# A change to a kernel

A Trainium2 kernel in raw Bass. Each change is traced through the code before it is run; then its result is given, and at the end why.

## The inputs

From the reference program:

~~~python
kernel_name = 'mk_gnn_ffn_d1_gnn_r8_1ee2d4'
~~~

The reference program's inputs, by name, type and shape:

~~~text
x: float32 [1250, 512]
src: int32 [41250]
dst: int32 [41250]
L0_gnn_wc: float32 [512, 512]
L0_gnn_wn: float32 [512, 512]
L0_gnn_bias: float32 [512]
L0_ffn_Wr: float32 [512, 8]
L0_ffn_br: float32 [8]
L0_ffn_W1: float32 [8, 512, 512]
L0_ffn_b1: float32 [8, 512]
L0_ffn_W2: float32 [8, 512, 512]
L0_ffn_b2: float32 [8, 512]
~~~

## The kernel

This version passes the check below. Parts that the changes do not touch are left out, as marked.

~~~python
import numpy as np
import concourse.bass as bass
from concourse import mybir
from contextlib import ExitStack
P = 128
H = 512
KC = H // P
N = 1250
E_EDGES = 41250
NEXP = 8
NT = -(-N // P)
LAST = N - (NT - 1) * P
NS = NT * P
# ... lines 14 to 22 left out
QN = 32
QB = P // QN
QC = QN * SB
ROW = H + 2
TOKT = (N - NEXP) // P + NEXP
SLOTS = TOKT * P
PAD_SRC, PAD_DST = 16384, 8192
N_PAD_EDGES = ETP * P - E_EDGES
EPS = 1e-5
# ... lines 32 to 39 stand in the diff
ACT_TILES_0 = [r for r in range(TPC) if r % 8]
BASE = [P * r // TPC - MARGIN for r in range(TPC)]
# ... lines 42 to 58 left out
T_EARLY = T_BASE + P
T_TRI = T_BASE + ETP
# ... lines 61 to 70 stand in the diff
    p = np.arange(P)
    t[:, T_ID:T_ID + P] = np.eye(P)
    t[:, T_TRI:T_TRI + P] = p[:, None] < p[None, :]
    t[:, T_IOTA:T_BASE] = np.arange(WC, dtype=np.float16).view(np.float32)
    t[:, T_SMALL:T_PAD] = np.arange(TOKT)
# ... lines 76 to 89 stand in the diff
    if not isinstance(n, int) or n > 0:
        eng.wait_ge(sem, n)
class Chain:
    def __init__(self, eng, sem, base=0):
        self.eng, self.sem, self.base, self.n = eng, sem, base, 0
    def mark(self, ins):
        self.n += 1
        ins.then_inc(self.sem, 1)
        return self.n
    def need(self, n):
        self.eng.wait_ge(self.sem, self.base + n)
    def link(self, ins):
        self.need(self.mark(ins))
def build(nc, x, src, dst, wc, wn, bias, Wr, br, W1, b1, W2, b2, tab, out):
    f32, bf16, f16, i32 = mybir.dt.float32, mybir.dt.bfloat16, mybir.dt.float16, mybir.dt.int32
    f32r = mybir.dt.float32r
    ALU, ACT, AX = mybir.AluOpType, mybir.ActivationFunctionType, mybir.AxisListType.X
# ... lines 107 to 109 left out
    with ctx:
        def sb(name, shape, dt):
            return ctx.enter_context(nc.sbuf_tensor(name, shape, dt))
# ... lines 113 to 141 left out
        X = xrow[:, :].rearrange("p (i c) -> p i c", i=NT)
        xT = sb("xT", [P, KC * P], f32)
        y_out = xrow[:, 0:H]
        b2_b = xrow[:, NT * ROW - NEXP * H:]
        hid = sb("hid", [P, H], f32)[:, :]
        xn = sb("xn", [P, H], f32)
        bias_b = sb("bias_b", [P, H], f32)
# ... lines 149 to 162 stand in the diff
        onesb = sb("onesb", [P, P], bf16)
        onesf = sb("onesf", [P, P], f32)
        r0 = W1_LATE * KC * H
        raw = w1_sb[:, r0:r0 + 2 * 3 * P].bitcast(i32).rearrange("p (a c) -> p a c", a=2)
# ... lines 167 to 184 left out
        rcount = sb("rcount", [P, 1], f32)
        stat2 = sb("stat2", [P, 6], f32)
# ... lines 187 to 203 stand in the diff
        tiles_to = sb("tiles_to", [P, NEXP], f32)
        first_slot = sb("first_slot", [P, NEXP], f32)
        past = carve(TOKT * NEXP).rearrange("p (j e) -> p j e", j=TOKT)
        exp_f = sb("exp_f", [P, TOKT], f32)
        exp_i = sb("exp_i", [P, TOKT], i32)
        exp_hot = carve(TOKT * NEXP).rearrange("p (j e) -> p j e", j=TOKT)
        b1_sel = sb("b1_sel", [P, TOKT, KC], f32)
        b1_col = sb("b1_col", [P, KC], f32)
# ... lines 212 to 223 stand in the diff
        bankT = pb("bankT", [P, H])
# ... lines 225 to 238 stand in the diff
            b1col_ready""".split()
        S = {n: sem(n) for n in names}
        x_loaded = [sem(f"x_loaded{i}") for i in range(NT)]
        wn_loaded = [sem(f"wn_loaded{c}") for c in range(KC)]
        edges_loaded = [sem(f"edges_loaded{c}") for c in range(3)]
        rows_got = [sem(f"rows_got{j}") for j in range(AHEAD)]
        def s(name):
            return S[name]
# ... lines 247 to 250 left out
        def _(sp):
# ... lines 252 to 256 left out
            def load_last_edges():
                full = (E_EDGES - 2 * P * P) // P
                at = (2 * P + full) * P
# ... lines 260 to 297 left out
            with sp.Else():
                sp.wait_ge(s("lhs_ready"), 3)
                sp.dma_start(wide_iota, tab[:, T_COLS:]).then_inc(s("wide_loaded"), 16)
                def store_beta(i):
                    sp.wait_ge(s("beta_whole"), i + 1)
                    sp.dma_start(beta_rows[bass.ds(i * P, P), :], whole_beta).then_inc(s("beta_stored"), 16)
# ... lines 304 to 308 left out
            for e in range(W2_LATE):
                if e == W2_LATE - 1:
                    sp.wait_ge(rows_got[AHEAD - 1], 16)
                sp.dma_start(w2v[:, e], W2[e].rearrange("(k p) n -> p k n", p=P)).then_inc(s("w2_loaded"), 16)
# ... lines 313 to 316 left out
        def _(pool):
            pool.memset(eps[:, :], EPS).then_inc(s("consts_ready"), 1)
# ... lines 319 to 330 stand in the diff
            last_node, last_beta = pool.to_reg(N - 1), pool.to_reg(NS - 1)
            pool.wait_ge(s("small_loaded"), 64)
            pool.wait_ge(s("alpha_added"), NT)
            with pool.Fori(0, NT) as i:
                pool.tensor_tensor(X[:, bass.ds(i, 1), 0:H].squeeze(1), X[:, bass.ds(i, 1), 0:H].squeeze(1),
                                   bias_b[:, :], ALU.add).then_inc(s("bias_added"), 1)
# ... lines 337 to 340 left out
            with pool.Else():
                pool.wait_ge(s("beta_stored"), 16 * NT)
                pool.wait_ge(s("slow_lists"), 2)
                def gather(t, h):
                    wait_for(pool, s("edge_summed"), t + h * ETP)
                    pool.tensor_copy(gather_col[:, :], gather_at[:, bass.ds(t, 1)]).then_inc(s("col_ready"), 1)
# ... lines 347 to 352 left out
                for h in range(2):
                    gather(0, h)
# ... lines 355 to 364 stand in the diff
                pool.indirect_dma_start(rows[:, j, :], None, node_rows,
                                        bass.IndirectOffsetOnAxis(ap=node_i[:, j:j + 1], axis=0),
# ... lines 367 to 378 left out
        def _(act):
            def bank_evac(c, q):
                nc.scalar.activation(chunk[:, :, q * QN:(q + 1) * QN],
                                     bankA[q][:, 0:QC].rearrange("p (d s) -> p s d", s=SB), ACT.Copy,
                                     accum_out=bank_sums[:, bass.ds(c * QB + q, 1)]).then_inc(s("bank_out"), 1)
# ... lines 384 to 412 left out
            def body(i, first=False, final=False):
                def bank(q):
# ... lines 415 to 472 left out
            def second_norm(i):
                act.wait_ge(s("var2_ready"), i + 1)
# ... lines 475 to 501 stand in the diff
            def xs_evac(j):
                act.wait_ge(s("xs_turned"), j + 1)
                nc.scalar.copy(xT[:, :], bankT[:, :]).then_inc(s("xs_out"), 1)
# ... lines 505 to 517 left out
        def _(dve):
# ... lines 519 to 525 left out
            def edge_parts(c0, c1):
                for c in range(c0, c1):
                    dve.wait_ge(edges_loaded[c], 16 * (4 if c == 2 else 2))
                at = slice(c0 * P, c1 * P)
                V.tensor_scalar(lane_i[:, at], raw[:, 0, at], P - 1, None, ALU.bitwise_and)
                return ch.mark(V.tensor_scalar(block_i[:, at], raw[:, 0, at], 7, None, ALU.arith_shift_right))
            def edge_floats(c0, c1, parts):
                ch.need(parts)
                at = slice(c0 * P, c1 * P)
                V.tensor_scalar(rawf[:, 0, at], lane_i[:, at], 0.5, None, ALU.add)
                V.scalar_tensor_tensor(rawf[:, 1, at], raw[:, 1, at], float(SB), block_i[:, at], ALU.mult,
                                       ALU.add).then_inc(s("edges_float"), 1)
            def keys(c0, c1):
                dve.wait_ge(s("edges_turned"), c1)
                end = min(c1 * P, ETP)
                if c0 == 0:
                    V.tensor_tensor(key[:, 0:P], bankC[:, 0:P], tabs[:, T_BASE:T_EARLY],
                                    ALU.subtract).then_inc(s("keys_out"), 1)
                else:
                    V.tensor_copy(key[:, P:ETP], bankC[:, 0:ETP - P]).then_inc(s("keys_out"), 1)
# ... lines 546 to 552 stand in the diff
            parts = edge_parts(0, 1)
            dve.wait_ge(s("std_ready"), 1)
            V.reciprocal(rstd[:, :], std[:, :]).then_inc(s("rstd_ready"), 1)
            dve.wait_ge(s("rstd_ready"), 1)
            V.tensor_scalar(xn[:, :], X[:, 0, 0:H], mv[:, 0:1], rstd[:, :], ALU.subtract,
                            ALU.mult).then_inc(s("xn_ready"), 1)
            edge_floats(0, 1, parts)
            dve.wait_ge(s("tables_loaded"), 16)
# ... lines 561 to 563 left out
            def add_alpha(i):
                dve.wait_ge(s("alpha_done"), i + 1)
                V.tensor_tensor(X[:, bass.ds(i, 1), 0:H].squeeze(1), X[:, bass.ds(i, 1), 0:H].squeeze(1),
                                bankC[:, :], ALU.add).then_inc(s("alpha_added"), 1)
            def body(i, first=False, second=False, final=False):
                on_act = ACT_TILES_0 if first else ACT_TILES
                late = 4 if first else 0
# ... lines 571 to 627 left out
            dve.wait_ge(s("bank_out"), NT * QB)
            ch.link(V.tensor_reduce(count[:, :], bank_sums[:, :], AX, ALU.max))
            V.tensor_scalar(checks[:, 1:2], count[:, :], float(ADJ_EXACT), None, ALU.is_ge).then_inc(s("sums_checked"), 1)
            dve.wait_ge(s("checks_summed"), 1)
            ch.link(V.tensor_reduce(flag_f[:, :], bankB[:, 0:2], AX, ALU.add))
            V.tensor_scalar(flag_i[:, :], flag_f[:, :], float(N_PAD_EDGES), None, ALU.subtract).then_inc(s("flag_ready"), 1)
            dve.wait_ge(s("b1_turned"), 1)
            V.tensor_copy(b1T[:, :], bankC[:, 0:NEXP * KC]).then_inc(s("b1_ready"), 1)
            def second_norm(i, ch):
                ch.link(V.bn_stats(stat2[:, :], part[:, :]))
                V.tensor_copy(taker[:, 0:1], stat2[:, 0:1])
                V.bn_aggr(mv2[:, 0:2], stat2[:, :]).then_inc(s("var2_ready"), 1)
                dve.wait_ge(s("std2_ready"), i + 1)
                ch.link(V.reciprocal(mv2[:, 1:2], std2[:, :]))
# ... lines 642 to 647 stand in the diff
                def graph_out(i, par):
                    c = Chain(dve, s("dve_fast"), i * 4)
                    Xi = X[:, bass.ds(i, 1), 0:H].squeeze(1)
                    dve.wait_ge(s("counts_done"), i + 1)
                    c.link(V.tensor_tensor(count[:, :], bankA[2 + par][:, 0:1], padding[:, bass.ds(i, 1)], ALU.add))
                    c.link(V.reciprocal(rcount[:, :], count[:, :]))
                    dve.wait_ge(s("sums_done"), i + 1)
                    wait_for(dve, s("x1_kept"), i)
                    dve.wait_ge(s("bias_added"), i + 1)
                    V.scalar_tensor_tensor(part[:, :], bankA[par][:, :], rcount[:, 0:1], Xi, ALU.mult, ALU.add).then_inc(s("x1_ready"), 1)
                    dve.wait_ge(s("x1_ready"), i + 1)
                    second_norm(i, c)
# ... lines 660 to 668 stand in the diff
                    wait_for(dve, s("beta_stored"), i * 16)
                    V.tensor_tensor(whole_beta, beta[:, 0, bass.ds(i, 1), :].squeeze(1),
                                    beta[:, 1, bass.ds(i, 1), :].squeeze(1), ALU.add).then_inc(s("beta_whole"), 1)
# ... lines 672 to 683 left out
                V.tensor_scalar(gather_at, dst_f, float(NS - 1), None, ALU.min).then_inc(s("slow_lists"), 1)
                dve.wait_ge(s("wide_loaded"), 16)
                for h in range(2):
# ... lines 687 to 697 left out
                    sums = [bankA[0], bankA[1], bankA[2], bankA[3], bankT]
                    for b in range(HB):
# ... lines 700 to 703 left out
                        V.scalar_tensor_tensor(X[:, i, 0:H], sums[b][:, :], rcount[:, 0:1], X[:, i, 0:H],
                                               ALU.mult, ALU.add).then_inc(s("slow_x1"), 1)
                dve.wait_ge(s("slow_x1"), NT)
                def block_norm(i):
                    wait_for(dve, s("x1_kept"), i)
                    wait_for(dve, s("xn2_ready"), i)
                    V.tensor_copy(part[:, :], X[:, bass.ds(i, 1), 0:H].squeeze(1)).then_inc(s("x1_ready"), 1)
# ... lines 711 to 766 stand in the diff
                                    tiles_to[:, :].unsqueeze(1).broadcast_to(ft), ALU.is_ge))
            ch.link(V.tensor_reduce(exp_f[:, :], past[:, :, :], AX, ALU.add))
            ch.link(V.tensor_scalar(exp_f[:, :], exp_f[:, :], float(NEXP - 1), None, ALU.min))
            V.tensor_copy(exp_i[:, :], exp_f[:, :]).then_inc(s("experts_ready"), 1)
            ch.link(V.tensor_tensor(exp_hot[:, :, :], iota8.unsqueeze(1).broadcast_to(ft),
                                    exp_f[:, :].unsqueeze(2).broadcast_to(ft), ALU.is_equal))
            dve.wait_ge(s("b1_ready"), 1)
# ... lines 774 to 780 left out
            def xs_norm(j):
                wait_for(dve, s("xs_turned"), j)
                r = rows[:, bass.ds(j, 1), :].squeeze(1)
                V.tensor_scalar(xn[:, :], r[:, 0:H], r[:, H:H + 1], r[:, H + 1:H + 2], ALU.subtract,
                                ALU.mult).then_inc(s("xs_ready"), 1)
            def h_evac(j):
                dve.wait_ge(s("h_done"), j + 1)
                V.tensor_copy(hid, bankB[:, :]).then_inc(s("h_out"), 1)
                wait_for(dve, s("hT_ready"), j)
                V.tensor_copy(b1_col[:, :], b1_sel[:, bass.ds(j, 1), :].squeeze(1)).then_inc(s("b1col_ready"), 1)
            def add_b2(j):
                e = dve.value_load(exp_i[0:1, bass.ds(j, 1)], min_val=0, max_val=NEXP - 1)
                r = rows[:, bass.ds(j, 1), 0:H].squeeze(1)
                V.scalar_tensor_tensor(r, b2_b[:, bass.ds(e * H, H)], gate_s[:, bass.ds(j, 1)], r, ALU.mult,
                                       ALU.add).then_inc(s("b2_added"), 1)
            def result(j):
# ... lines 797 to 799 left out
                r = rows[:, bass.ds(j, 1), :].squeeze(1)
# ... lines 801 to 813 stand in the diff
            dve.wait_ge(s("at_slots"), 2)
# ... lines 815 to 820 stand in the diff
                if first:
# ... lines 822 to 834 left out
            result(TOKT - 1)
# ... lines 836 to 844 stand in the diff
                if c0:
# ... lines 846 to 851 left out
            def turn(c, k):
                pe.wait_ge(s("bank_out"), (c + 1) * QB)
                wait_for(pe, s("turned_out"), c * ROUNDS + k)
                for b in range(k * TURN, min((k + 1) * TURN, SB)):
                    at = (b - k * TURN) * P
                    last = mm(bankR[:, at:at + P], chunk[:, b, :], diff[:, :], start=True, stop=True)
                last.then_inc(s("turned"), 1)
            def tiles(i, g, first, final):
                pe.wait_ge(s("hot_ready"), i * NG + (g + 1))
                pe.wait_ge(s("stairs_ready"), i * NG + (g + 1))
                for r in range(g * GRP, (g + 1) * GRP):
                    for c, q, k0, n, col in segments(r):
# ... lines 864 to 866 left out
                        if start:
                            if c == 1:
                                pe.wait_ge(s("bank_out"), i * QB + (q + 1))
                            elif not first:
                                pe.wait_ge(s("bank_out"), i * QB + (q + 1 - QB))
                        last = mm(bankA[q][:, col:col + n], ring[:, r, 0:P], ring[:, r, P + k0:P + k0 + n],
                                  start=start, stop=True, skip_group_check=True)
                last.then_inc(s("tiles_done"), 1)
# ... lines 875 to 881 stand in the diff
                    last = nc.tensor.transpose(bankT[:, c * P:(c + 1) * P], xn[:, c * P:(c + 1) * P], ident)
# ... lines 883 to 889 stand in the diff
                pe.wait_ge(s("xT_ready"), i + 1)
# ... lines 891 to 944 left out
            mm(bankB[:, 0:2], onesf[:, :], checks[:, :], start=True, stop=True).then_inc(s("checks_summed"), 1)
# ... lines 946 to 951 left out
            def second_turn(i):
                pe.wait_ge(s("xn2_ready"), i + 1)
                for c in range(KC):
                    last = nc.tensor.transpose(bankT[:, c * P:(c + 1) * P], xn[:, c * P:(c + 1) * P], ident)
# ... lines 956 to 970 stand in the diff
                    last.then_inc(s("counts_done"), 1)
# ... lines 972 to 990 stand in the diff
                    pe.wait_ge(s("got_rows"), (t + 1) * 16)
                    pe.wait_ge(s("wide_ready"), t + 1)
                    for b in range(HB):
                        hot_b = wide_hot[:, b * P:(b + 1) * P]
                        mm(acc[b][:, :], hot_b, got_row, start=first, stop=True, skip_group_check=True)
                        last = mm(bankB[:, b:b + 1], hot_b, onesf[:, 0:1], start=first and b == 0, stop=True,
                                  skip_group_check=True)
                    last.then_inc(s("edge_summed"), 1)
                for h in range(2):
                    if h:
                        pe.wait_ge(s("slow_x1"), HB)
                    edge(h * ETP, first=True)
# ... lines 1003 to 1032 stand in the diff
                    last = nc.tensor.transpose(bankT[:, c * P:(c + 1) * P], xn[:, c * P:(c + 1) * P], ident)
                last.then_inc(s("xs_turned"), 1)
# ... lines 1035 to 1056 left out
            pe.wait_ge(s("experts_ready"), 1)
            xs_turn(0)
            pe.wait_ge(s("w1_loaded"), 16 * NEXP)
# ... lines 1060 to 1066 stand in the diff
            pe.wait_ge(s("w2_loaded"), 16 * NEXP)
            down(0)
# ... lines 1069 to 1096 left out
~~~

## The check

Each version is built for the chip and then run in the instruction-level simulator with its race detector on. The run must end, and the outputs must be finite and agree with the reference within bounds. A version can fail by a data race, a semaphore race, a deadlock, NaN or inf, wrong values, a read of memory that it has not written, or a refusal by the build. The simulator fills memory that was never written with NaN and refuses most reads of bytes that still belong to an earlier tile.

## Change 1, to the kernel above

~~~diff
--- before.py
+++ after.py
@@ -32,8 +32,9 @@
 HB = NT // 2
 TURN = 4
 ROUNDS = -(-SB // TURN)
-NPAY = 6
-POOL_HOTS = 3
+NPAY = 4
+EARLY = NT - 4
+GATE_SCALE = 8192.0
 AHEAD = 4
 ADJ_EXACT = 2048
 ACT_TILES = [r for r in range(TPC) if (r + 1) * 20 // TPC > r * 20 // TPC]
@@ -61,10 +62,11 @@
 T_SMALL = T_TRI + P
 T_PAD = T_SMALL + TOKT
 T_PAY = T_PAD + NT
-T_PLACE = T_PAY + NT * NPAY
+T_PLACE = T_PAY + 2 * NT
 T_DIFF = T_PLACE + NT * NEXP
 T_TRI8 = T_DIFF + P
-T_COLS = T_TRI8 + NEXP * NEXP
+T_PICK = T_TRI8 + NEXP * NEXP
+T_COLS = T_PICK + NEXP
 T_WIDE = HB * P
 def tables():
     t = np.zeros((P, T_COLS + T_WIDE), np.float32)
@@ -76,14 +78,14 @@
     t[:, T_BASE:T_BASE + ETP] = [SB * (P * i + b) for i in range(NT) for b in BASE]
     tok = P * np.arange(NT)[None, :] + p[:, None]
     t[:, T_PAD:T_PAD + NT] = tok >= N
-    pay = np.zeros((P, NT, NPAY))
-    pay[:, :, 0], pay[:, :, 1], pay[:, :, 2] = (tok - tok % P) * (tok < N), p[:, None] * (tok < N), tok < N
-    t[:, T_PAY:T_PAY + NT * NPAY] = pay.reshape(P, -1)
+    t[:, T_PAY:T_PAY + NT] = (tok + 1) * (tok < N)
+    t[:, T_PAY + NT:T_PLACE] = (tok < N) * GATE_SCALE
     t[:, T_PLACE:T_DIFF] = (np.arange(NEXP) + NEXP - 1 + 8 * NEXP * (tok >= N)[:, :, None]).reshape(P, -1)
     d = np.eye(P) / 2 - np.eye(P, k=-1) / 2
     d[0, P - 1] = 0.5
     t[:, T_DIFF:T_DIFF + P] = d
-    t[:, T_TRI8:T_COLS] = np.tril(np.ones((NEXP, NEXP)), -1).reshape(-1)
+    t[:, T_TRI8:T_PICK] = np.tril(np.ones((NEXP, NEXP)), -1).reshape(-1)
+    t[:, T_PICK:T_COLS] = p[:, None] % QN == np.arange(NEXP)
     t[:, T_COLS:] = np.arange(T_WIDE)
     return t
 def wait_for(eng, sem, n):
@@ -149,14 +151,15 @@
         part = sb("part", [P, H], f32)
         hidT = part[:, :]
         chunk = sb("chunk", [P, SB, P], f16)
-        lane_hot = chunk[:, :, :].bitcast(bf16)
+        lane_hot = chunk[:, :, :]
         tabs = sb("tabs", [P, T_COLS], f32)
         ident = tabs[:, T_ID:T_ID + P]
         iota8 = tabs[:, T_SMALL:T_SMALL + NEXP]
         iota_tiles = tabs[:, T_SMALL:T_PAD]
         iota16 = tabs[:, T_IOTA:T_BASE].bitcast(f16)
         not_top = tabs[:, T_PLACE:T_PLACE + NT * NEXP].rearrange("p (i e) -> p i e", i=NT)
-        tri8 = tabs[:, T_TRI8:T_COLS].rearrange("p (e f) -> p e f", e=NEXP)
+        tri8 = tabs[:, T_TRI8:T_PICK].rearrange("p (e f) -> p e f", e=NEXP)
+        pick = tabs[:, T_PICK:T_COLS]
         padding = tabs[:, T_PAD:T_PAD + NT]
         diff = sb("diff", [P, P], f16)
         trib = sb("trib", [P, P], bf16)
@@ -187,17 +190,20 @@
         mv2 = sb("mv2", [P, 2], f32)
         std2 = sb("std2", [P, 1], f32)
         gather_col = sb("gather_col", [P, 1], i32)
-        wr_sb = sb("wr_sb", [P, KC, NEXP], f32)
+        wr_sb = sb("wr_sb", [P, KC, QN], f32)
+        parts_sb = sb("parts_sb", [P, P], f32)
         br_b = sb("br_b", [P, NEXP], f32)
         b1_rows = sb("b1_rows", [NEXP * KC, P], f32)
         b1T = sb("b1T", [P, NEXP * KC], f32)
-        used = [TOKT * ROW]
+        used = [max(TOKT * ROW, NT * NS // 2 + 2 * NT * P)]
         def carve(n):
             used[0] += n
             assert used[0] <= NT * NS // 2 + 2 * KC * H
             return mid[:, used[0] - n:used[0]]
         logit, eqmax, shifted, expo, place = (carve(NT * NEXP).rearrange("p (i e) -> p i e", i=NT) for _ in range(5))
         hot = sb("hot", [P, NT, NEXP], bf16)
+        hot_sum = sb("hot_sum", [P, NT, NEXP], bf16)
+        token_scale = tabs[:, T_PAY + NT:T_PLACE]
         top, best, esum, slot_f = (sb(n, [P, NT], f32) for n in ("top", "best", "esum", "slot_f"))
         tiles_i = sb("tiles_i", [P, NEXP], i32)
         before = sb("before", [P, NEXP, NEXP], f32)
@@ -212,12 +218,14 @@
         row_at = sb("row_at", [P, 1], i32)
         gate = sb("gate", [P, NT], f32)
         gate_rest = sb("gate_rest", [P, NT], f32)
-        pay = sb("pay", [P, NT, NPAY], bf16)
-        slot_tile, slot_lane_f = sb("slot_tile", [P, NT], i32), sb("slot_lane_f", [P, NT], f32)
+        pay = sb("pay", [P, NT, NPAY], f16)
+        rank_tile, slot_lane = sb("rank_tile", [P, NT], i32), sb("slot_lane", [P, NT, 2], f16)
+        slot_tile = sb("slot_tile", [P, NT], f32)
         tile_hot = carve(NT * TOKT).rearrange("p (i j) -> p i j", i=NT)
-        sent = carve(NT * NPAY * TOKT // 2).bitcast(bf16).rearrange("p (i v j) -> p i v j", i=NT, v=NPAY)
+        sent = carve(NT * NPAY * TOKT // 2).bitcast(f16).rearrange("p (i v j) -> p i v j", i=NT, v=NPAY)
         got = carve(3 * TOKT).rearrange("p (v j) -> p v j", v=3)
         out_f = sb("out_f", [P, TOKT], f32)
+        empty = sb("empty", [P, TOKT], f32)
         node_i, out_i = sb("node_i", [P, TOKT], i32), sb("out_i", [P, TOKT], i32)
         gate_s = sb("gate_s", [P, TOKT], f32)
         bankA = [pb(f"bankA{q}", [P, H]) for q in range(QB)]
@@ -225,14 +233,14 @@
         bankB = pb("bankB", [P, H])
         bankC = pb("bankC", [P, H])
         bankR = pb("bankR", [P, H])
-        names = """pads_loaded tables_loaded more_tables small_loaded wc_loaded w1_loaded w2_loaded pad_rows_zero
+        names = """pads_loaded tables_loaded more_tables small_loaded wc_loaded w1_loaded w2_loaded pad_rows_zero wr_zero
             edge_pads_set lists_checked casts_ready consts_ready edges_float edges_turned lanes_out keys_out
             stats_ready
             var_ready std_ready rstd_ready xn_ready bias_added xT_turned xT_ready beta_done beta_hi
             beta_rest lhs_ready alpha_done alpha_added hot_ready tiles_done bank_out turned turned_out
             sums_checked checks_summed flag_ready dve_pre took took_slow counts_done sums_done x1_ready
-            x1_kept dve_fast dve_slow var2_ready std2_ready xn2_ready xn2_turned xT2_ready logits_done
-            shift_ready exp_ready chosen ranked dve_route slots_ready lanes_ready experts_ready b1_ready
+            x1_kept dve_fast dve_slow var2_ready std2_ready xn2_ready xn2_turned xT2_ready parts_done parts_out logits_done
+            shift_ready exp_ready chosen hot_summed ranked routed dve_route lanes_ready experts_ready b1_ready
             b1_turned b2_loaded b2_added stairs_ready rows_kept rows_stored later_rows sent_ready at_slots
             nodes_ready xs_ready xs_turned xs_out h_done h_out h_turned hT_ready y_done y_ready y_stored
             beta_whole beta_stored wide_loaded slow_lists dve_lists col_ready got_rows wide_ready edge_summed slow_x1
@@ -319,12 +327,14 @@
             pool.memset(onesb[:, :], 1.0).then_inc(s("consts_ready"), 1)
             pool.memset(raw[:, 0, 2 * P:3 * P], PAD_SRC)
             pool.memset(raw[:, 1, 2 * P:3 * P], PAD_DST).then_inc(s("edge_pads_set"), 1)
+            pool.memset(wr_sb[:, :, :], 0.0).then_inc(s("wr_zero"), 1)
             pool.memset(onesf[:, :], 1.0).then_inc(s("consts_ready"), 1)
             pool.wait_ge(s("wc_loaded"), 16)
             pool.dma_start(tabs[:, T_EARLY:T_COLS], tab[:, T_EARLY:T_COLS]).then_inc(s("more_tables"), 16)
             pool.dma_start(bias_b[:, :], bias.partition_broadcast(P)).then_inc(s("small_loaded"), 16)
             pool.dma_start(br_b[:, :], br.partition_broadcast(P)).then_inc(s("small_loaded"), 16)
-            pool.dma_start(wr_sb[:, :, :], Wr.rearrange("(k p) n -> p k n", p=P)).then_inc(s("small_loaded"), 16)
+            pool.wait_ge(s("wr_zero"), 1)
+            pool.dma_start(wr_sb[:, :, 0:NEXP], Wr.rearrange("(k p) n -> p k n", p=P)).then_inc(s("small_loaded"), 16)
             pool.dma_start(b1_rows[:, :], b1.rearrange("e (c p) -> (e c) p", p=P)).then_inc(s("small_loaded"), 16)
             def take_wait(took, col):
                 pool.tensor_tensor(taker[:, col:col + 1], eps[:, :], eps[:, :], ALU.add).then_inc(took, 1)
@@ -355,10 +365,6 @@
                     with pool.Fori(1, ETP) as t:
                         gather(t, h)
             pool.nop()
-            pool.wait_ge(s("slots_ready"), 1)
-            for i in range(POOL_HOTS):
-                last = pool.tensor_scalar(lane_hot[:, i, :], iota16[:, 0:P], slot_lane_f[:, i:i + 1], None, ALU.is_equal)
-            last.then_inc(s("lanes_ready"), 1)
             pool.wait_ge(s("rows_stored"), 16 * NT)
             pool.wait_ge(s("nodes_ready"), 1)
             for j in range(TOKT):
@@ -475,27 +481,36 @@
                 nc.scalar.activation(std2[:, :], mv2[:, 1:2], ACT.Sqrt, bias=eps[:, 0:1]).then_inc(s("std2_ready"), 1)
                 nc.scalar.copy(X[:, bass.ds(i, 1), 0:H].squeeze(1), part[:, :]).then_inc(s("x1_kept"), 1)
                 act.wait_ge(s("xn2_turned"), i + 1)
+                wait_for(act, s("parts_done"), i)
+                nc.scalar.copy(xT[:, :], bankT[:, :]).then_inc(s("xT2_ready"), 1)
+            def parts_copy(i):
+                act.wait_ge(s("parts_done"), i + 1)
                 wait_for(act, s("logits_done"), i)
-                nc.scalar.copy(xT[:, :], bankT[:, :]).then_inc(s("xT2_ready"), 1)
+                nc.scalar.copy(parts_sb[:, :], bankR[:, 0:P]).then_inc(s("parts_out"), 1)
             act.wait_ge(s("flag_ready"), 1)
             slow = act.value_load(flag_i[0:1, 0:1], min_val=0, max_val=1 << 30)
             with act.If(slow == 0):
-                def block_out(i, par, final=False):
+                def block_out(i, par, first=False, final=False):
                     if not final:
                         act.wait_ge(s("sums_done"), i + 1)
                         widen(i + 2, par)
+                    if not first:
+                        parts_copy(i - 1)
                     second_norm(i)
-                block_out(0, 0)
+                block_out(0, 0, first=True)
                 block_out(1, 1)
                 with act.Fori(1, NT // 2 - 1) as m:
                     for par in range(2):
                         block_out(m * 2 + par, par)
                 block_out(NT - 2, 0, final=True)
                 block_out(NT - 1, 1, final=True)
+                parts_copy(NT - 1)
             with act.Else():
                 second_norm(0)
+                parts_copy(0)
                 with act.Fori(1, NT) as i:
                     second_norm(i)
+                    parts_copy(i)
             act.nop()
             act.wait_ge(s("shift_ready"), 1)
             nc.scalar.activation(expo[:, :, :], shifted[:, :, :], ACT.Exp).then_inc(s("exp_ready"), 1)
@@ -546,7 +561,8 @@
             def rest_of_tables():
                 dve.wait_ge(s("more_tables"), 16)
                 V.tensor_copy(trib[:, :], tabs[:, T_TRI:T_TRI + P])
-                V.tensor_copy(pay[:, :, :], tabs[:, T_PAY:T_PAY + NT * NPAY].rearrange("p (i v) -> p i v", i=NT))
+                V.tensor_copy(pay[:, :, 0], tabs[:, T_PAY:T_PAY + NT])
+                V.memset(hot_sum[:, 0, :], 0.0).then_inc(s("hot_summed"), 1)
                 V.tensor_copy(diff[:, :], tabs[:, T_DIFF:T_DIFF + P]).then_inc(s("casts_ready"), 1)
                 V.tensor_tensor(key[:, P:ETP], key[:, P:ETP], tabs[:, T_EARLY:T_TRI],
                                 ALU.subtract).then_inc(s("keys_out"), 1)
@@ -642,6 +658,52 @@
                 wait_for(dve, s("xn2_turned"), i)
                 V.tensor_scalar(xn[:, :], part[:, :], mv2[:, 0:1], mv2[:, 1:2], ALU.subtract, ALU.mult).then_inc(s("xn2_ready"), 1)
                 V.tensor_copy(X[:, bass.ds(i, 1), H:H + 2].squeeze(1), mv2[:, :]).then_inc(s("rows_kept"), 1)
+            def choose(i):
+                c = Chain(dve, s("routed"), i * 5)
+                of = bass.ds(i, 1)
+                dve.wait_ge(s("logits_done"), i + 1)
+                mine = logit[:, of, :].squeeze(1)
+                c.link(V.tensor_tensor(mine, bankB[:, bass.ds(i * NEXP, NEXP)], br_b[:, :], ALU.add))
+                c.link(V.tensor_reduce(top[:, of], mine, AX, ALU.max))
+                at_top = eqmax[:, of, :].squeeze(1)
+                c.link(V.tensor_scalar(at_top, mine, top[:, of], None, ALU.is_equal))
+                c.link(V.scalar_tensor_tensor(place[:, of, :].squeeze(1), at_top, -float(NEXP - 1),
+                                              not_top[:, of, :].squeeze(1), ALU.mult, ALU.add))
+                c.link(V.tensor_reduce(best[:, of], place[:, of, :].squeeze(1), AX, ALU.min))
+                V.tensor_scalar(hot[:, of, :].squeeze(1), iota8, best[:, of], None, ALU.is_equal).then_inc(s("chosen"), 1)
+            def add_hot(i):
+                dve.wait_ge(s("chosen"), i + 1)
+                dve.wait_ge(s("hot_summed"), i + 1)
+                V.tensor_tensor(hot_sum[:, bass.ds(i + 1, 1), :].squeeze(1), hot_sum[:, bass.ds(i, 1), :].squeeze(1),
+                                hot[:, bass.ds(i, 1), :].squeeze(1), ALU.add).then_inc(s("hot_summed"), 1)
+            ch = Chain(dve, s("dve_route"))
+            full = [P, NT, NEXP]
+            def over_exp(ap):
+                return ap.unsqueeze(2).broadcast_to(full)
+            ranks = bankC[:, 0:NT * NEXP].rearrange("p (i e) -> p i e", e=NEXP)
+            def rank_of(i0, i1):
+                picked = ch.mark(V.tensor_tensor(past[:, i0:i1, :], ranks[:, i0:i1, :], hot[:, i0:i1, :], ALU.mult))
+                ch.need(picked)
+                return ch.mark(V.tensor_reduce(slot_f[:, i0:i1], past[:, i0:i1, :], AX, ALU.add))
+            def tile_of(i0, i1):
+                return ch.mark(V.tensor_scalar(rank_tile[:, i0:i1], slot_f[:, i0:i1], P / 2 - 0.5, 1.0 / P, ALU.subtract,
+                                               ALU.mult))
+            def lane_of(i0, i1):
+                two = [P, i1 - i0, 2]
+                return ch.mark(V.scalar_tensor_tensor(slot_lane[:, i0:i1, :],
+                                                      rank_tile[:, i0:i1].unsqueeze(2).broadcast_to(two), -float(P),
+                                                      slot_f[:, i0:i1].unsqueeze(2).broadcast_to(two), ALU.mult, ALU.add))
+            def lane_hots(i0, i1):
+                n = i1 - i0
+                pairs = [P, n, P // 2, 2]
+                return V.tensor_tensor(lane_hot[:, i0:i1, :].rearrange("p i (h t) -> p i h t", t=2),
+                                       iota16[:, 0:P].rearrange("p (h t) -> p h t", t=2).unsqueeze(1).broadcast_to(pairs),
+                                       slot_lane[:, i0:i1, :].unsqueeze(2).broadcast_to(pairs), ALU.is_equal)
+            def early_lanes(i0, i1):
+                ch.need(rank_of(i0, i1))
+                ch.need(tile_of(i0, i1))
+                ch.need(lane_of(i0, i1))
+                lane_hots(i0, i1).then_inc(s("lanes_ready"), 1)
             dve.wait_ge(s("flag_ready"), 1)
             slow = dve.value_load(flag_i[0:1, 0:1], min_val=0, max_val=1 << 30)
             with dve.If(slow == 0):
@@ -660,9 +722,18 @@
                     assert c.n == 4
                 graph_out(0, 0)
                 graph_out(1, 1)
-                with dve.Fori(1, NT // 2) as m:
+                with dve.Fori(1, NT // 2 - 1) as m:
                     for par in range(2):
+                        choose(m * 2 + (par - 2))
+                        add_hot(m * 2 + (par - 2))
                         graph_out(m * 2 + par, par)
+                for i in range(NT - 2, NT):
+                    if i == NT - 2:
+                        dve.wait_ge(s("ranked"), EARLY)
+                        early_lanes(0, EARLY)
+                    choose(i - 2)
+                    add_hot(i - 2)
+                    graph_out(i, i % 2)
             with dve.Else():
                 dve.wait_ge(s("lhs_ready"), 3)
                 def rejoin(i):
@@ -711,56 +782,52 @@
                     dve.wait_ge(s("x1_ready"), i + 1)
                     second_norm(i, Chain(dve, s("dve_slow"), 4 * HB + i * 2))
                 block_norm(0)
-                with dve.Fori(1, NT) as i:
+                with dve.Fori(1, NT - 1) as i:
                     block_norm(i)
+                    choose(i - 1)
+                    add_hot(i - 1)
+                block_norm(NT - 1)
+                dve.wait_ge(s("ranked"), NT - 2)
+                early_lanes(0, EARLY)
             dve.nop()
-            ch = Chain(dve, s("dve_route"))
-            dve.wait_ge(s("logits_done"), NT)
-            full = [P, NT, NEXP]
-            def over_exp(ap):
-                return ap.unsqueeze(2).broadcast_to(full)
-            def over_tiles(ap):
-                return ap.unsqueeze(1).broadcast_to(full)
-            logits = bankB[:, 0:NT * NEXP].rearrange("p (i e) -> p i e", e=NEXP)
-            ch.link(V.tensor_tensor(logit[:, :, :], logits, over_tiles(br_b[:, :]), ALU.add))
-            ch.link(V.tensor_reduce(top[:, :], logit[:, :, :], AX, ALU.max))
+            choose(NT - 2)
+            add_hot(NT - 2)
+            dve.wait_ge(s("ranked"), NT - 1)
+            early_lanes(EARLY, NT - 1)
+            choose(NT - 1)
             V.tensor_tensor(shifted[:, :, :], logit[:, :, :], over_exp(top[:, :]), ALU.subtract).then_inc(s("shift_ready"), 1)
-            ch.link(V.tensor_tensor(eqmax[:, :, :], logit[:, :, :], over_exp(top[:, :]), ALU.is_equal))
-            ch.link(V.scalar_tensor_tensor(place[:, :, :], eqmax[:, :, :], -float(NEXP - 1), not_top, ALU.mult, ALU.add))
-            ch.link(V.tensor_reduce(best[:, :], place[:, :, :], AX, ALU.min))
-            V.tensor_tensor(hot[:, :, :], over_tiles(iota8), over_exp(best[:, :]), ALU.is_equal).then_inc(s("chosen"), 1)
-            dve.wait_ge(s("exp_ready"), 1)
-            ch.link(V.tensor_reduce(esum[:, :], expo[:, :, :], AX, ALU.add))
-            ch.link(V.reciprocal(gate[:, :], esum[:, :]))
-            ch.link(V.tensor_tensor(gate[:, :], gate[:, :], pay[:, :, 2], ALU.mult))
-            dve.wait_ge(s("ranked"), 1)
-            ch.link(V.tensor_scalar(tiles_i[:, :], bankC[:, P:P + NEXP], P / 2 - 0.5, 1.0 / P, ALU.add, ALU.mult))
-            ch.link(V.tensor_tensor(before[:, :, :], tri8, tiles_i[:, :].unsqueeze(1).broadcast_to([P, NEXP, NEXP]), ALU.mult))
-            ch.link(V.tensor_reduce(first_slot[:, :], before[:, :, :], AX, ALU.add))
-            ch.link(V.scalar_tensor_tensor(place[:, :, :], over_tiles(first_slot[:, :]), float(P),
-                                           bankC[:, 0:NT * NEXP].rearrange("p (i e) -> p i e", e=NEXP), ALU.mult, ALU.add))
-            ch.link(V.tensor_tensor(place[:, :, :], place[:, :, :], hot[:, :, :], ALU.mult))
-            ch.link(V.tensor_reduce(slot_f[:, :], place[:, :, :], AX, ALU.add))
-            ch.link(V.tensor_scalar(slot_tile[:, :], slot_f[:, :], P / 2 - 0.5, 1.0 / P, ALU.subtract, ALU.mult))
-            V.scalar_tensor_tensor(slot_lane_f[:, :], slot_tile[:, :], -float(P), slot_f[:, :], ALU.mult,
-                                   ALU.add).then_inc(s("slots_ready"), 1)
-            dve.wait_ge(s("slots_ready"), 1)
+            dve.wait_ge(s("ranked"), NT)
+            tiled = ch.mark(V.tensor_scalar(tiles_i[:, :], bankC[:, P:P + NEXP], P / 2 - 0.5, 1.0 / P, ALU.add, ALU.mult))
+            ranked = rank_of(NT - 1, NT)
+            ch.need(tiled)
+            counted = ch.mark(V.tensor_tensor(before[:, :, :], tri8,
+                                              tiles_i[:, :].unsqueeze(1).broadcast_to([P, NEXP, NEXP]), ALU.mult))
+            ch.need(ranked)
+            placed = tile_of(NT - 1, NT)
+            ch.need(counted)
+            firsts = ch.mark(V.tensor_reduce(first_slot[:, :], before[:, :, :], AX, ALU.add))
+            ch.need(placed)
+            laned = lane_of(NT - 1, NT)
+            ch.need(firsts)
+            held = ch.mark(V.tensor_tensor(place[:, :, :], hot[:, :, :], first_slot[:, :].unsqueeze(1).broadcast_to(full),
+                                           ALU.mult))
+            ch.need(laned)
+            lane_hots(NT - 1, NT).then_inc(s("lanes_ready"), 1)
+            ch.need(held)
+            ch.link(V.tensor_reduce(slot_tile[:, :], place[:, :, :], AX, ALU.add))
+            ch.link(V.tensor_tensor(slot_tile[:, :], slot_tile[:, :], rank_tile[:, :], ALU.add))
             sh = [P, NT, TOKT]
-            V.tensor_tensor(tile_hot[:, :, :], iota_tiles.unsqueeze(1).broadcast_to(sh),
-                            slot_tile[:, :].unsqueeze(2).broadcast_to(sh), ALU.is_equal)
-            for i in range(POOL_HOTS, NT):
-                last = V.tensor_scalar(lane_hot[:, i, :], iota16[:, 0:P], slot_lane_f[:, i:i + 1], None, ALU.is_equal)
-            ch.link(last)
-            def send(v):
-                sh = [P, NT, NPAY // 2, TOKT]
-                V.tensor_tensor(sent[:, :, v:v + NPAY // 2, :], tile_hot[:, :, :].unsqueeze(2).broadcast_to(sh),
-                                pay[:, :, v:v + NPAY // 2].unsqueeze(3).broadcast_to(sh), ALU.mult).then_inc(s("sent_ready"), 1)
-            send(0)
+            ch.link(V.tensor_tensor(tile_hot[:, :, :], iota_tiles.unsqueeze(1).broadcast_to(sh),
+                                    slot_tile[:, :].unsqueeze(2).broadcast_to(sh), ALU.is_equal))
+            V.tensor_tensor(sent[:, :, 0, :], tile_hot[:, :, :], pay[:, :, 0].unsqueeze(2).broadcast_to(sh),
+                            ALU.mult).then_inc(s("sent_ready"), 1)
             dve.wait_ge(s("at_slots"), 1)
-            V.tensor_copy(node_i[:, :], bankC[:, 2 * P:2 * P + TOKT]).then_inc(s("nodes_ready"), 1)
+            V.tensor_scalar(node_i[:, :], bankC[:, 2 * P:2 * P + TOKT], 1.0, 0.0, ALU.subtract,
+                            ALU.max).then_inc(s("nodes_ready"), 1)
+            V.tensor_scalar(empty[:, :], bankC[:, 2 * P:2 * P + TOKT], 0.0, float(SLOTS), ALU.is_equal, ALU.mult)
             dve.wait_ge(s("nodes_ready"), 1)
-            ch.link(V.scalar_tensor_tensor(out_f[:, :], bankC[:, 2 * P + TOKT:2 * P + 2 * TOKT], -float(SLOTS), node_i[:, :], ALU.mult, ALU.add))
-            V.tensor_scalar(out_i[:, :], out_f[:, :], float(SLOTS), None, ALU.add)
+            ch.link(V.tensor_copy(out_f[:, :], node_i[:, :]))
+            V.tensor_tensor(out_i[:, :], out_f[:, :], empty[:, :], ALU.add)
             ft = [P, TOKT, NEXP]
             ch.link(V.tensor_tensor(tiles_to[:, :], first_slot[:, :], tiles_i[:, :], ALU.add))
             ch.link(V.tensor_tensor(past[:, :, :], iota_tiles.unsqueeze(2).broadcast_to(ft),
@@ -801,13 +868,19 @@
                 V.tensor_copy(row_at[:, :], out_i[:, bass.ds(j, 1)])
                 V.scalar_tensor_tensor(y_out, bankA[0][:, :], gate_s[:, bass.ds(j, 1)], r[:, 0:H], ALU.mult,
                                        ALU.add).then_inc(s("y_ready"), 1)
+            dve.wait_ge(s("exp_ready"), 1)
+            ch.link(V.tensor_reduce(esum[:, :], expo[:, :, :], AX, ALU.add))
+            ch.link(V.reciprocal(gate[:, :], esum[:, :]))
+            ch.link(V.tensor_tensor(gate[:, :], gate[:, :], token_scale, ALU.mult))
+            ch.link(V.tensor_copy(pay[:, :, 1], gate[:, :]))
+            ch.link(V.tensor_tensor(gate_rest[:, :], gate[:, :], pay[:, :, 1], ALU.subtract))
+            ch.link(V.tensor_copy(pay[:, :, 2], gate_rest[:, :]))
+            ch.link(V.tensor_tensor(pay[:, :, 3], gate_rest[:, :], pay[:, :, 2], ALU.subtract))
+            sh = [P, NT, NPAY - 1, TOKT]
+            V.tensor_tensor(sent[:, :, 1:NPAY, :], tile_hot[:, :, :].unsqueeze(2).broadcast_to(sh),
+                            pay[:, :, 1:NPAY].unsqueeze(3).broadcast_to(sh), ALU.mult).then_inc(s("sent_ready"), 1)
             dve.wait_ge(rows_got[0], 16)
             xs_norm(0)
-            ch.link(V.tensor_copy(pay[:, :, 3], gate[:, :]))
-            ch.link(V.tensor_tensor(gate_rest[:, :], gate[:, :], pay[:, :, 3], ALU.subtract))
-            ch.link(V.tensor_copy(pay[:, :, 4], gate_rest[:, :]))
-            ch.link(V.tensor_tensor(pay[:, :, 5], gate_rest[:, :], pay[:, :, 4], ALU.subtract))
-            send(NPAY // 2)
             dve.wait_ge(rows_got[1], 16)
             xs_norm(1)
             h_evac(0)
@@ -815,6 +888,7 @@
             ch.link(V.tensor_copy(got[:, :, :], bankR[:, 0:3 * TOKT].rearrange("p (v j) -> p v j", v=3)))
             ch.link(V.tensor_tensor(gate_s[:, :], got[:, 0, :], got[:, 1, :], ALU.add))
             ch.link(V.tensor_tensor(gate_s[:, :], gate_s[:, :], got[:, 2, :], ALU.add))
+            ch.link(V.tensor_scalar(gate_s[:, :], gate_s[:, :], 1.0 / GATE_SCALE, None, ALU.mult))
             def step(j, first=False):
                 xs_norm(j + 1)
                 h_evac(j)
@@ -836,9 +910,9 @@
         @block.tensor
         def _(pe):
             mm = nc.tensor.matmul
-            def warm(n):
+            def warm(bank, n):
                 for _ in range(n):
-                    mm(bankA[QB - 1][:, :], onesb[:, :], onesb[:, :].unsqueeze(1).broadcast_to([P, H // P, P]),
+                    mm(bank[:, :], onesb[:, :], onesb[:, :].unsqueeze(1).broadcast_to([P, H // P, P]),
                        start=True, stop=True)
             def turn_edges(c0, c1):
                 pe.wait_ge(s("edges_float"), 1 if c0 == 0 else 2)
@@ -875,7 +949,7 @@
             def body(i, first=False, second=False, final=False):
                 if first:
                     pe.wait_ge(s("consts_ready"), 2)
-                    warm(12)
+                    warm(bankA[QB - 1], 12)
                     pe.wait_ge(s("tables_loaded"), 16)
                 pe.wait_ge(s("xn_ready"), i + 1)
                 for c in range(KC):
@@ -883,7 +957,7 @@
                 last.then_inc(s("xT_turned"), 1)
                 if first:
                     turn_edges(0, 1)
-                    warm(2)
+                    warm(bankA[QB - 1], 2)
                 else:
                     tiles(i, 0, first, final)
                     tiles(i, 1, first, final)
@@ -956,15 +1030,28 @@
                 last.then_inc(s("xn2_turned"), 1)
             def router(i):
                 pe.wait_ge(s("xT2_ready"), i + 1)
+                wait_for(pe, s("parts_out"), i)
                 for c in range(KC):
-                    last = mm(bankB[:, bass.ds(i * NEXP, NEXP)], xT[:, c * P:(c + 1) * P], wr_sb[:, c, :],
-                              start=c == 0, stop=c == KC - 1)
-                last.then_inc(s("logits_done"), 1)
+                    last = mm(bankR[c * QN:(c + 1) * QN, 0:P], wr_sb[:, c, :], xT[:, c * P:(c + 1) * P],
+                              start=True, stop=True, skip_group_check=True)
+                last.then_inc(s("parts_done"), 1)
+            def join(i):
+                pe.wait_ge(s("parts_out"), i + 1)
+                wait_for(pe, s("routed"), i * 5 - 4)
+                mm(bankB[:, bass.ds(i * NEXP, NEXP)], parts_sb[:, :], pick, start=True,
+                   stop=True).then_inc(s("logits_done"), 1)
+            def rank(i):
+                pe.wait_ge(s("chosen"), i + 1)
+                pe.wait_ge(s("hot_summed"), i + 1)
+                at = bankC[:, bass.ds(i * NEXP, NEXP)]
+                mm(at, trib[:, :], hot[:, bass.ds(i, 1), :].squeeze(1), start=True, stop=True, skip_group_check=True)
+                return mm(at, onesb[:, :], hot_sum[:, bass.ds(i, 1), :].squeeze(1), start=False, stop=True,
+                          skip_group_check=True)
             pe.wait_ge(s("beta_rest"), NT)
             pe.wait_ge(s("flag_ready"), 1)
             slow = pe.value_load(flag_i[0:1, 0:1], min_val=0, max_val=1 << 30)
             with pe.If(slow == 0):
-                def sums(i, par, first=False):
+                def sums(i, par, first=False, second=False, late=False):
                     for d in range(NT):
                         last = mm(bankA[2 + par][:, 0:1], adj[:, d, bass.ds(i * P, P)], onesb[:, 0:1], start=d == 0,
                                   stop=d == NT - 1, skip_group_check=True)
@@ -972,19 +1059,38 @@
                     pe.wait_ge(s("lhs_ready"), i + 2)
                     for d in range(NT - 1 if first else 0, NT):
                         last = partial(d, par)
+                        if d == 2 and not first and not second:
+                            join(i - 2)
                         if d == HB and not first:
                             second_turn(i - 1)
                     last.then_inc(s("sums_done"), 1)
                     if not first:
                         router(i - 1)
+                    if not first and not second:
+                        if late:
+                            pe.wait_ge(s("dve_route"), 1)
+                        rank(i - 2).then_inc(s("ranked"), 1)
+                pe.wait_ge(s("b1_ready"), 1)
                 sums(0, 0, first=True)
-                sums(1, 1)
-                with pe.Fori(1, NT // 2) as m:
+                sums(1, 1, second=True)
+                for i in range(2, 4):
+                    pe.wait_ge(s("x1_ready"), i - 1)
+                    sums(i, i % 2)
+                with pe.Fori(2, NT // 2 - 1) as m:
                     for par in range(2):
                         pe.wait_ge(s("x1_ready"), m * 2 + (par - 1))
                         sums(m * 2 + par, par)
+                for i in range(NT - 2, NT):
+                    pe.wait_ge(s("x1_ready"), i - 1)
+                    sums(i, i % 2, late=True)
+                join(NT - 2)
+                pe.wait_ge(s("x1_ready"), NT - 1)
+                warm(bankA[0], 9)
                 second_turn(NT - 1)
+                warm(bankA[0], 2)
                 router(NT - 1)
+                rank(NT - 2).then_inc(s("ranked"), 1)
+                join(NT - 1)
             with pe.Else():
                 acc = [bankA[0], bankA[1], bankA[2], bankA[3], bankT]
                 def edge(t, first=False):
@@ -1003,30 +1109,31 @@
                     with pe.Fori(1, ETP) as t:
                         edge(t + h * ETP)
                 pe.wait_ge(s("slow_x1"), NT)
-                with pe.Fori(0, NT) as i:
+                pe.wait_ge(s("b1_ready"), 1)
+                second_turn(0)
+                router(0)
+                join(0)
+                with pe.Fori(1, NT) as i:
                     second_turn(i)
                     router(i)
+                    join(i)
+                    rank(i - 1).then_inc(s("ranked"), 1)
             pe.nop()
-            pe.wait_ge(s("chosen"), 1)
-            hv = hot[:, :, :].rearrange("p i e -> p (i e)")
-            W = NT * NEXP
-            mm(bankC[:, 0:W], trib[:, :], hv, start=True, stop=True, skip_group_check=True)
-            for k in range(1, NT):
-                mm(bankC[:, k * NEXP:W], onesb[:, :], hv[:, 0:W - k * NEXP], start=False, stop=True,
-                   skip_group_check=True)
-            for k in range(NT):
-                last = mm(bankC[:, P:P + NEXP], onesb[:, :], hv[:, k * NEXP:(k + 1) * NEXP], start=False, stop=True,
-                          skip_group_check=True)
-            last.then_inc(s("ranked"), 1)
-            pe.wait_ge(s("lanes_ready"), 1)
+            warm(bankA[0], 5)
+            rank(NT - 1)
+            mm(bankC[:, P:P + NEXP], onesb[:, :], hot_sum[:, NT - 1, :], start=False, stop=True, skip_group_check=True)
+            mm(bankC[:, P:P + NEXP], onesb[:, :], hot[:, NT - 1, :], start=False, stop=True,
+               skip_group_check=True).then_inc(s("ranked"), 1)
+            warm(bankA[0], 7)
             def to_slots(v, at, n):
                 for i in range(NT):
                     last = mm(at, lane_hot[:, i, :], sent[:, i, v:v + n, :].rearrange("p v j -> p (v j)"),
                               start=i == 0 and v > 0, stop=True, skip_group_check=True)
                 return last
+            pe.wait_ge(s("lanes_ready"), 3)
             pe.wait_ge(s("sent_ready"), 1)
-            to_slots(1, bankC[:, 2 * P:2 * P + 2 * TOKT], 2)
             to_slots(0, bankC[:, 2 * P:2 * P + TOKT], 1).then_inc(s("at_slots"), 1)
+            warm(bankA[1], 22)
             def xs_turn(j):
                 pe.wait_ge(s("xs_ready"), j + 1)
                 for c in range(KC):
@@ -1060,7 +1167,7 @@
             up(0)
             xs_turn(1)
             pe.wait_ge(s("sent_ready"), 2)
-            to_slots(3, bankR[:, 0:3 * TOKT], 3).then_inc(s("at_slots"), 1)
+            to_slots(1, bankR[:, 0:3 * TOKT], NPAY - 1).then_inc(s("at_slots"), 1)
             h_turn(0)
             up(1)
             xs_turn(2)
~~~

### Trace

1. Hunks in order.
- Constants: NPAY becomes 4, EARLY = NT - 4 = 6 and GATE_SCALE are new, POOL_HOTS goes. N = 1250 gives NT = 10, HB = 5, KC = 4, TOKT = 17.
- Table: T_PAY shrinks to 2*NT columns, and T_PICK adds 8.
- `lane_hot` turns f16; `pick` is named.
- SBUF: `wr_sb` is 32 wide, `parts_sb`, `hot_sum` and `empty` are new, the carve base moves, and `pay`, `sent` and `slot_lane` are f16.
- Semaphores: wr_zero, parts_done, parts_out, hot_summed and routed come; slots_ready goes.
- Pool: zeroes wr_sb and loses its lane_hot share.
- ACT: `parts_copy` from bankR.
- DVE: `choose`, `add_hot`, `early_lanes` inside the branches, a rewritten route tail, and gate work moved later.
- PE: router into bankR quadrants, `join` into bankB, `rank` per tile into bankC, more `warm` calls.

2. Tables. `pay[:, :, 0]` holds tok + 1, at most 1250, exact in f16. `token_scale` is 8192 or 0. `pick` lies in `tabs[:, T_EARLY:T_COLS]`, which the more_tables DMA loads. wide_iota still starts at T_COLS. Consistent.

3. Is wr_sb written before its DMA? `pool.memset(wr_sb...).then_inc(s("wr_zero"), 1)`, then `pool.wait_ge(s("wr_zero"), 1)` ahead of the DMA. Columns 8..31 are zero, and small_loaded still reaches 64 from four DMAs.

4. Carve space. Base is max(17*514 = 8738, 6400 + 2560 = 8960) = 8960; the limit is 6400 + 4096 = 10496. Carved: 400 + 136 + 136 + 170 + 340 + 51 = 1233, ending at 10193. The assertion holds. What else uses that part of `mid` is in lines left out.

5. Router. Output is `bankR[c*32:(c+1)*32, 0:P]` with a 32-column stationary operand. The Trainium skill's tensor-engine page allows output starts at 0/32/64/96 as column tiles, and its PSUM page makes a `start` clear only the quadrants written, so four starts do not disturb each other. Rewriting: `wait_for(pe, s("parts_out"), i)` puts ACT's previous read first. `parts_copy(i)` waits parts_done i+1 and logits_done i, which protects parts_sb from join(i-1). xT is guarded by `wait_for(act, s("parts_done"), i)`.

6. Does join collide with DVE on bankB? join(i) waits routed at 5i - 4, which is the first link of choose(i-1), the one that reads bankB. i = 2 waits 6, i = 8 waits 36. Each choose makes five links, so base i*5 is correct. Closed by that wait.

7. Fast path, does the order turn? sums(2): join(0) needs parts_out 1, from block_out(1). rank(0) needs chosen 1, from choose(0), which DVE issues before graph_out(2). Middle, sums(5): join(3) needs parts_out 4 from block_out(4); second_turn(4) needs graph_out(4); rank(3) needs choose(3), issued after graph_out(4). No cycle shows. hot_summed is 1 after the memset and i+2 after add_hot(i); rank(i) asks for i+1, which is add_hot(i-1).

8. bankC. sums(7) gives ranked 6. DVE at i = 8 waits 6, then early_lanes(0, 6) reads bankC. PE's rank(6) waits `dve_route` 1, the mark on that read. rank(8) leaves ranked 9; early_lanes(6, 9) reads before chosen 10, which rank(9) awaits. rank(9)'s first matmul clears the bank's bits, so columns P.. and 2P.. overwrite first and then add. Correct.

9. Warm-ups. `warm(bankA[0], 9)` follows x1_ready 9, after block 8's read of bankA[0]. bankA[1] is warmed after xn2_ready 10 has been met. Ordered.

10. Now the chain counter. `ch = Chain(dve, s("dve_route"))` has moved ahead of `dve.If(slow == 0)`. Question: does `ch.n`, a Python number, agree with the semaphore on the path taken? Both branches are traced at build; only one runs. early_lanes makes four marks: two in rank_of, one in tile_of, one in lane_of.
- If branch: early_lanes(0, EARLY) takes n from 0 to 4, with waits 1, 2, 3, 4.
- Else branch: early_lanes(0, EARLY) is traced again, and n goes from 4 to 8.
- After `dve.nop()`, nothing printed sets n or base back; the printed lines run straight to `choose(NT - 2)`.

11. Fast run with these numbers: dve_route is 4 after the If body. After the branch, early_lanes(6, 9) marks its multiply, so the semaphore becomes 5 and n becomes 9. `ch.need(picked)` is `wait_ge(dve_route, 9)`. No other engine increments dve_route; PE only waits on it. DVE stops there for ever.

12. Slow run: the Else body's first mark makes the semaphore 1 while n is 5, so `wait_ge(dve_route, 5)` stops DVE inside the branch.

13. Could an unseen line mend this? Some Else lines are left out. If one rebinds `ch` to another semaphore, early_lanes and the tail pick up that object, since the closure reads the variable late. The tail would then wait on a count that includes Else-only marks, which a fast run never made: at least need 5 against 1. An earlier `ch.n` reset would have concerned the dve_pre chain, since the route chain was formerly created after the branches. The contrast is graph_out, which builds a fresh Chain with base i*4 for this purpose. The finding stands.

14. What waits behind it: DVE never reaches choose(9) or the third lanes_ready, so PE stops in rank(9) at chosen 10, ACT at shift_ready, and Pool at nodes_ready. No engine can advance dve_route.

15. Other places, briefly. The gate split into f16 parts stays in range, at most 8192. at_slots counts 1 then 2 as before. `lane_hots` reads f16 iota16 and slot_lane pairs, legal for VectorE in SBUF. These come after the stall.

16. Weighing: the dve_route mismatch is certain on either runtime path and on every schedule. Reuse of `chunk` and `mid` by early writes rests partly on unseen waits and is only a possibility. The forecast is a run that never ends, with DVE waiting for dve_route 9 while it holds 5.

Verdict before the run: it deadlocks (chance of passing: 4 in 100).

### Result

The version deadlocked.

~~~text
DeadlockException: Deadlock detected!
simulate(): machine quiescent with 19 timeline(s) still parked — deadlock:
  core 0 I-181: parked on SemWait { wait: SyncWait { sync_type: semaphore, id: 217, ant_name: Some("rows_got3"), wait_mode: sem_ge_imm, wait_value: Some(16), wait_reg: None }, receive_overhead_ns: 0 }
  core 0 I-2256: parked on SemWait { wait: SyncWait { sync_type: semaphore, id: 162, ant_name: Some("dve_route"), wait_mode: sem_ge_imm, wait_value: Some(9), wait_reg: None }, receive_overhead_ns: 7 }
  core 0 I-294: parked on SemWait { wait: SyncWait { sync_type: semaphore, id: 175, ant_name: Some("nodes_ready"), wait_mode: sem_ge_imm, wait_value: Some(1), wait_reg: None }, receive_overhead_ns: 8 }
[cut]
~~~

## Trying a fix

Steps 10 and 11 found this: I-2256 parks on `dve_route` at 9 while the If branch made 5 increments possible. The `nodes_ready` and `rows_got3` parks are downstream. The repair must start one fresh chain before each branch's first `early_lanes`, so either path leaves n at 4.

~~~diff
--- before.py
+++ after.py
@@ -677,5 +677,4 @@
                 V.tensor_tensor(hot_sum[:, bass.ds(i + 1, 1), :].squeeze(1), hot_sum[:, bass.ds(i, 1), :].squeeze(1),
                                 hot[:, bass.ds(i, 1), :].squeeze(1), ALU.add).then_inc(s("hot_summed"), 1)
-            ch = Chain(dve, s("dve_route"))
             full = [P, NT, NEXP]
             def over_exp(ap):
@@ -731,4 +730,5 @@
                     if i == NT - 2:
                         dve.wait_ge(s("ranked"), EARLY)
+                        ch = Chain(dve, s("dve_route"))
                         early_lanes(0, EARLY)
                     choose(i - 2)
@@ -789,4 +789,5 @@
                 block_norm(NT - 1)
                 dve.wait_ge(s("ranked"), NT - 2)
+                ch = Chain(dve, s("dve_route"))
                 early_lanes(0, EARLY)
             dve.nop()
~~~

Each branch now traces four marks from zero, and the tail continues at 5 on both paths. The helpers read `ch` late, so they use the fresh chain. PE's wait for `dve_route` 1 still matches the first bankC read. The remaining risk is a fault hidden behind the stall: the route tail, the carved space, or the reuse of `chunk`, which rests on left-out waits. Chance of passing: 77 in 100.

The patched version passed the check.

The run confirms that the fast path, the one `flag_i` chose in the failing run, now ends with outputs in bounds; no chip run was made. The count of 5 in the text before the patch needs one correction: the If branch makes four increments, and the first mark after the branches makes the fifth. The Else hunk was traced but not run, so it rests on the count. The patch cures the fault: each branch gets its own chain, no wait is added, and nothing is given up. A fresh chain before each `early_lanes(0, EARLY)` is not the only repair: that chain could be passed in as an argument, as `second_norm(i, ch)` does, with the tail's chain started at base 4.

## Why change 1 failed

The deciding rule is in the code: `mark` adds to `self.n` when the kernel is traced, and `need` waits for `self.base + n`, whichever branch runs. Before the change the route chain was created after both branches, so none of its marks lay inside one. A chip would be harmed too: the debugging page of the Trainium skill names unsatisfiable semaphore waits as a cause of hangs.

The trace in hindsight. The forecast before the first run was right, and steps 10 and 11 decided it. The failing run settles the doubt of step 13 for the fast path: no left-out line mends the count there. Step 12's slow path was not run, but follows from the same arithmetic as far as the printed lines go. Step 4's other users of `mid` and step 16's reuse of `chunk` rested on left-out lines; the patched version completed without a reported fault there. One sentence is false: step 15 closes with "These come after the stall", but on the fast path `early_lanes(0, EARLY)` issues its `lane_hots` before the stall, and only the later `lane_hots` calls, the gate split and `at_slots` come after it. The verdict does not rest on that sentence.

To carry over. When a host-side counter that sets semaphore wait values is moved ahead of a runtime branch, count its marks over both traced bodies and compare the total with the increments that a run of one branch makes.
